# A change to a kernel

A Trainium2 kernel in raw Bass. Each change is traced through the code before it is run; then its result is given, and at the end why.

## The inputs

From the reference program:

~~~python
kernel_name = 'mk_hybrid_d2_jaxref_r8_5ebb2f'
~~~

The reference program's inputs, by name, type and shape:

~~~text
L0_attn_a_x: float32 [4, 512, 128]
L0_attn_a_w_qkv: float32 [128, 384]
L0_attn_a_b_qkv: float32 [384]
L0_attn_a_w_out: float32 [128, 128]
L0_attn_a_b_out: float32 [128]
L0_attn_a_w1_rpe: float32 [1, 32]
L0_attn_a_b1_rpe: float32 [32]
L0_attn_a_w2_rpe: float32 [32, 16]
L0_attn_a_b2_rpe: float32 [16]
L0_attn_b_Wq: float32 [128, 128]
L0_attn_b_Wk: float32 [128, 128]
L0_attn_b_Wv: float32 [128, 128]
L0_attn_b_Wo: float32 [128, 128]
L0_attn_b_bo: float32 [128]
L0_attn_b_gamma: float32 [128]
L0_attn_b_beta: float32 [128]
L0_ffn_gate_w: float32 [8, 128]
L0_ffn_w1: float32 [8, 128, 512]
L0_ffn_w2: float32 [8, 512, 128]
L1_attn_a_w_in: float32 [128, 512]
L1_attn_a_conv_w: float32 [256, 1, 4]
L1_attn_a_conv_b: float32 [256]
L1_attn_a_w_xproj: float32 [256, 32]
L1_attn_a_w_dt: float32 [256, 256]
L1_attn_a_b_dt: float32 [256]
L1_attn_a_A_log: float32 [256, 16]
L1_attn_a_D: float32 [256]
L1_attn_a_w_out: float32 [256, 128]
L1_attn_a_ln_g: float32 [128]
L1_attn_a_ln_b: float32 [128]
L1_attn_b_Wq: float32 [128, 128]
L1_attn_b_Wk: float32 [128, 128]
L1_attn_b_Wv: float32 [128, 128]
L1_attn_b_Wb: float32 [128, 4]
L1_attn_b_conv_q: float32 [128, 1, 4]
L1_attn_b_conv_k: float32 [128, 1, 4]
L1_attn_b_conv_v: float32 [128, 1, 4]
L1_attn_b_g: float32 [32]
L1_attn_b_Wo: float32 [128, 128]
L1_ffn_gate_weight: float32 [32, 128]
L1_ffn_gate_bias: float32 [32]
L1_ffn_w_gate: float32 [32, 128, 64]
L1_ffn_w_up: float32 [32, 128, 64]
L1_ffn_w_down: float32 [32, 64, 128]
L1_ffn_shared_w_gate: float32 [128, 64]
L1_ffn_shared_w_up: float32 [128, 64]
L1_ffn_shared_w_down: float32 [64, 128]
L1_ffn_anchor_w_gate: float32 [16, 128, 32]
L1_ffn_anchor_w_up: float32 [16, 128, 32]
L1_ffn_anchor_w_down: float32 [16, 32, 128]
~~~

## The kernel

This version passes the check below. Parts that the changes do not touch are left out, as marked.

~~~python
from contextlib import ExitStack
import concourse.bass as bass
from concourse import mybir
F32 = mybir.dt.float32
F32R = mybir.dt.float32r
BF16 = mybir.dt.bfloat16
I32 = mybir.dt.int32
ALU = mybir.AluOpType
ACT = mybir.ActivationFunctionType
AX_X = mybir.AxisListType.X
P = 128
B, T, D = 4, 512, 128
NT = B * T // P
TPB = T // P
LN_EPS = 1e-5
PHASES = [0, 1, 2, 3, 4, 5, 6, 7]
class Core:
    def __init__(self, nc, ctx):
# ... lines 19 to 21 left out
        self.xn = self.sb("xn", [P, NT, D])
        self.xnT = self.sb("xnT", [D, B * T])
        self.ident = self.sb("ident", [P, P])
        self.ident16 = self.sb("ident16", [P, P], BF16)
        self.eps = self.sb("eps", [P, 1])
        self.bank = [ctx.enter_context(nc.psum_tensor(f"bank{i}", [P, 512], F32)) for i in range(8)]
    def sb(self, name, shape, dt=F32, ctx=None):
        return (ctx or self.ctx).enter_context(self.nc.sbuf_tensor(name, shape, dt))
    def sem(self, name):
        s = self.nc.alloc_semaphore(name=name)
        self.own.append(s)
        return s
# ... lines 34 to 37 left out
class Link:
    def __init__(self, eng, sem, waited=None):
        self.eng, self.sem, self.n, self.base, self.waited = eng, sem, 0, 0, waited
    def __call__(self, ins):
        ins.then_inc(self.sem, 1)
        self.n += 1
        self.eng.wait_ge(self.sem, self.base + self.n)
        if self.waited is not None:
            self.eng.sem_inc(self.waited, 1)
    def start(self, i, per):
        self.first, self.n, self.base = self.n, 0, self.n + i * per
    def end(self, per, passes):
        assert self.n == per, (self.n, per)
        self.n, self.base = self.first + per * passes, 0
def bcast(ap, *dims):
    return bass.AP(ap.tensor, ap.offset, [ap.ap[0], *dims])
class Norm:
    def __init__(self, k, tag, ctx):
# ... lines 56 to 64 left out
        self.turned = k.sem(f"{tag}_turned")
        self.xnT_ready = k.sem(f"{tag}_xnT_ready")
    def statistics(self, dve, link, src):
        for j in range(NT):
            last = dve.bn_stats(self.stats[:, j, :], src[:, j, :])
# ... lines 70 to 73 left out
        dve.tensor_scalar(self.vare[:], self.mv[:, :, 1], LN_EPS, None, ALU.add).then_inc(self.var_ready, 1)
# ... lines 75 to 81 left out
    def normalise(self, dve, link):
        k = self.k
        dve.wait_ge(self.std_ready, 1)
        link(dve.reciprocal(self.rstd[:], self.std[:]))
        for j in range(NT):
            dve.tensor_scalar(k.xn[:, j, :], k.x[:, j, :], self.mv[:, j, 0:1], self.rstd[:, j:j + 1],
                              ALU.subtract, ALU.mult).then_inc(self.xn_ready, 1)
    def tensor(self, pe, src=None, ready=None):
        k = self.k
        src = k.xn if src is None else src
        ready = self.xn_ready if ready is None else ready
        for g in range(B):
            pe.wait_ge(ready, 4 * (g + 1))
            for j in range(4):
                last = pe.transpose(k.bank[g][:, j * P:(j + 1) * P], src[:, 4 * g + j, :], k.ident[:])
            last.then_inc(self.turned, 1)
    def scalar_copy(self, act):
        k = self.k
        for g in range(B):
            act.wait_ge(self.turned, g + 1)
            act.activation(k.xnT[:, g * T:(g + 1) * T], k.bank[g][:], ACT.Copy).then_inc(self.xnT_ready, 1)
def layer_attention(k, tag, w_qkv, b_qkv, w_out, b_out, w1_rpe, b1_rpe, w2_rpe, b2_rpe):
# ... lines 104 to 123 stand in the diff
            return k.sb(f"{tag}_{name}", shape, dt, ctx)
        def sem(name):
            return k.sem(f"{tag}_{name}")
        norm = Norm(k, tag, ctx)
        wqkv = sb("wqkv", [D, 3 * D])
        wout = sb("wout", [D, D])
        bqkv = sb("bqkv", [P, 3 * D])
        bout = sb("bout", [P, D])
        w1c = sb("w1c", [HID, 1])
# ... lines 133 to 169 stand in the diff
            sp.dma_start(w1c[:], w1_rpe.rearrange("a h -> h a"), allow_slow_non_contiguous=True).then_inc(loaded_r, 16)
            sp.dma_start(b1c[:], b1_rpe.rearrange("(h a) -> h a", a=1)).then_inc(loaded_r, 16)
            sp.dma_start(w2[:], w2_rpe).then_inc(loaded_r, 16)
            sp.dma_start(b2c[:], b2_rpe.rearrange("(h a) -> h a", a=1)).then_inc(loaded_r, 16)
            sp.dma_start(wqkv[:], w_qkv).then_inc(loaded_w, 16)
            sp.dma_start(bqkv[:], b_qkv.partition_broadcast(P)).then_inc(loaded_w, 16)
            sp.dma_start(wout[:], w_out).then_inc(loaded_w, 16)
# ... lines 177 to 292 stand in the diff
            for t in range(NT):
                dve.wait_ge(qkv_done, t + 1)
                ps = k.bank[4 + t % 4]
                dve.tensor_tensor(v[:, t, :], ps[:, 2 * D:3 * D], bqkv[:, 2 * D:3 * D], ALU.add)
                if t == 0:
# ... lines 298 to 334 stand in the diff
                xb = k.x[:, g * TPB:(g + 1) * TPB, :].rearrange("p j d -> p (j d)")
                dve.tensor_tensor(xb, xb, k.bank[4 + g][:], ALU.add).then_inc(added, 1)
        @block.tensor
        def _(pe):
            pe.wait_ge(act_order, 1)
# ... lines 340 to 407 stand in the diff
                last.then_inc(o_turned, 1)
            for g in range(B):
                pe.wait_ge(oT_ready, g + 1)
                for j in range(TPB):
                    last = pe.matmul(k.bank[4 + g][:, j * D:(j + 1) * D], oT[:, (g * TPB + j) * P:(g * TPB + j + 1) * P], wout[:], start=True, stop=True)
                last.then_inc(projected, 1)
def layer_moe_experts(k, tag, gate_w, w1, w2):
    nc = k.nc
    E, F = w1.shape[0], w1.shape[2]
    CAP = int(2.0 * T / E)
    FT = F // P
    OUT_BANKS = (6, 7, 3, 4)
    R = B * E
    assert CAP == P and CAP % 8 == 0 and E % 2 == 0 and FT == B
    with ExitStack() as ctx:
        def sb(name, shape, dt=F32):
            return k.sb(f"{tag}_{name}", shape, dt, ctx)
        def sem(name):
            return k.sem(f"{tag}_{name}")
# ... lines 427 to 432 left out
        table = sb("table", [P, 1])
# ... lines 434 to 436 left out
        rows = sb("rows", [R, 2, T])
# ... lines 438 to 441 left out
        slot = sb("slot", [R, T])
        slots = sb("slots", [P, E, NT])
# ... lines 444 to 446 left out
        left = sb("left", [P, NT, D])
        pick = sb("pick", [P, 2, NT, P], BF16)
        own = sb("own", [P, 2, NT])
        place = sb("place", [P, B, T])
# ... lines 451 to 455 left out
        loaded_w = [sem("loaded_w0"), sem("loaded_w1")]
        order, pool_order, number_made = sem("order"), sem("pool_order"), sem("number_made")
        gwT_turned, gwT_ready, logits_ready = sem("gwT_turned"), sem("gwT_ready"), sem("logits_ready")
        shifted, exped, probs_ready = sem("shifted"), sem("exped"), sem("probs_ready")
# ... lines 460 to 463 left out
        turned, place_ready, gate_ready = sem("pturned"), sem("place_ready"), sem("gate_ready")
# ... lines 465 to 467 left out
        def _(sp):
            sp.dma_start(gw[:], gate_w).then_inc(loaded_gw, 16)
            sp.sem_inc(w_used, 2)
            with sp.Fori(0, E // 2) as i:
                for s in range(2):
                    sp.wait_ge(w_used, i * 2 + s + 1)
                    sp.dma_start(w1s[:, s, :], w1[bass.ds(i * 2 + s, 1), :, :].rearrange("e d f -> d (e f)")).then_inc(loaded_w[s], 16)
                    sp.dma_start(w2s[:, s, :, :], w2[bass.ds(i * 2 + s, 1), :, :].rearrange("e (t p) d -> p (e t) d", p=P))\
                        .then_inc(loaded_w[s], 16)
        @block.gpsimd
        def _(pool):
            k.clear_past()
            pool.iota(number[:], [[1, P]], base=0, channel_multiplier=0, allow_small_or_imprecise_dtypes=True).then_inc(number_made, 1)
            pool.memset(ones[:], 1.0).then_inc(number_made, 1)
            pool.wait_ge(number_made, 2)
            pool.sem_inc(pick_used, 2)
            for i in range(2):
                pool.wait_ge(part_made, i + 1)
                pool.tensor_tensor(left[:], k.xn[:] if i == 0 else left[:], xpart[:, i, :, :], ALU.subtract).then_inc(part_taken, 1)
            pool.wait_ge(slots_ready, 1)
            with pool.Fori(0, E // 2) as i:
                for s in range(2):
                    pool.wait_ge(pick_used, i * 2 + s + 1)
                    pool.tensor_copy(own[:, s, :], slots[:, bass.ds(i * 2 + s, 1), :].rearrange("p e j -> p (e j)")).then_inc(own_ready, 1)
                    pool.wait_ge(own_ready, i * 2 + s + 1)
                    pool.sem_inc(own_seen, 1)
# ... lines 494 to 498 left out
        def _(act):
# ... lines 500 to 502 left out
            act.activation(xpart[:, 0, :, :], k.xn[:], ACT.Copy).then_inc(part_made, 1)
            act.wait_ge(shifted, 1)
            act.activation(probs[:], probs[:], ACT.Exp).then_inc(exped, 1)
            for i in range(2):
                act.wait_ge(part_taken, i + 1)
                act.activation(xpart[:, i + 1, :, :], left[:], ACT.Copy).then_inc(part_made, 1)
            act.activation(table[:], k.eps[:], ACT.Gelu)
            with act.Fori(0, E // 2) as i:
                for s in range(2):
# ... lines 512 to 514 left out
                    act.activation(xin[:], k.bank[0][:], ACT.Copy).then_inc(xin_copied, 1)
# ... lines 516 to 521 left out
        def _(dve):
            link = Link(dve, order)
            dve.sem_inc(gelu_done, 2)
            dve.sem_inc(out_added, B)
            dve.sem_inc(h_ready, 1)
            dve.sem_inc(y_done, 1)
            dve.sem_inc(y_ready, 1)
            dve.sem_inc(place_ready, 2)
# ... lines 530 to 535 left out
            dve.tensor_tensor(probs[:], logits, bcast(lmax[:, 0:1], (1, NT), (0, E)), ALU.subtract).then_inc(shifted, 1)
            dve.wait_ge(exped, 1)
            link(dve.tensor_reduce(psum_e[:], probs[:], AX_X, ALU.add))
            link(dve.reciprocal(prec[:], psum_e[:]))
            link(dve.tensor_tensor(probs[:], probs[:], bcast(prec[:, 0:1], (1, NT), (0, E)), ALU.mult))
# ... lines 541 to 543 left out
            link(dve.tensor_copy(rows[:, 0, :], k.bank[6][0:R, :]))
            for r in range(CAP // 8):
                link(dve.max(best[:], rows[:, r % 2, :]))
# ... lines 547 to 574 left out
        def _(pe):
# ... lines 576 to 604 left out
            def turn(e, s, n):
# ... lines 606 to 653 left out
def layer_linear_attention(k, tag, Wq, Wk, Wv, Wo, bo, gamma, beta):
    nc = k.nc
    with ExitStack() as ctx:
        def sb(name, shape, dt=F32):
            return k.sb(f"{tag}_{name}", shape, dt, ctx)
        def sem(name):
            return k.sem(f"{tag}_{name}")
# ... lines 661 to 683 left out
        loaded_w = sem("loaded_w")
        order, pool_order = sem("order"), sem("pool_order")
# ... lines 686 to 806 left out
def layer_scan(k, tag, w_in, conv_w, conv_b, w_xproj, w_dt, b_dt, A_log, Dskip, w_out, ln_g, ln_b):
    nc = k.nc
    DI, N = A_log.shape
# ... lines 810 to 814 left out
    with ExitStack() as ctx:
        def sb(name, shape, dt=F32):
            return k.sb(f"{tag}_{name}", shape, dt, ctx)
        def sem(name):
            return k.sem(f"{tag}_{name}")
# ... lines 820 to 846 left out
        loaded_w = sem("loaded_w")
        order, pool_order, act_order, waited = sem("order"), sem("pool_order"), sem("act_order"), sem("waited")
# ... lines 849 to 870 left out
        def _(pool):
# ... lines 872 to 875 left out
            for part in range(3):
                link(pool.affine_select(out=spread[:], in_=spread[:], compare_op=ALU.not_equal, fill=1.0, base=-2 * N * part,
                                        pattern=[[-1, 2 * N], [0, P]], channel_multiplier=1))
# ... lines 879 to 1079 left out
def layer_moe_tokens(k, tag, gate_weight, gate_bias, w_gate, w_up, w_down, s_gate, s_up, s_down, a_gate, a_up, a_down):
    nc = k.nc
    E, I = w_gate.shape[0], w_gate.shape[2]
    L, AI = a_gate.shape[0], a_gate.shape[2]
    SI = s_gate.shape[1]
    NG, TOPK, SCALE, ALPHA = 4, 6, 0.2, 0.1
# ... lines 1086 to 1092 left out
    STK = 3 * E + L
    with ExitStack() as ctx:
        def sb(name, shape, dt=F32):
            return k.sb(f"{tag}_{name}", shape, dt, ctx)
        def sem(name):
            return k.sem(f"{tag}_{name}")
# ... lines 1099 to 1111 left out
        score = sb("score", [P, NT, E])
# ... lines 1113 to 1133 left out
        rest = sb("rest", [P, NT, E])
        stack = sb("stack", [P, NT, STK], BF16)
# ... lines 1136 to 1142 left out
        loaded_gw, loaded_early, loaded_in, loaded_w = sem("loaded_gw"), sem("loaded_early"), sem("loaded_in"), sem("loaded_w")
        x_high_ready, x_low_ready, high_ready, low_ready = sem("x_high_ready"), sem("x_low_ready"), sem("high_ready"), sem("low_ready")
        early_done, early_kept, early_spread = sem("early_done"), sem("early_kept"), sem("early_spread")
        order, spread_made = sem("order"), sem("spread_made")
# ... lines 1147 to 1167 left out
        def _(pool):
# ... lines 1169 to 1174 left out
            for part in range(3):
                v = spread[:, 0:ET * P].rearrange("r (e i) -> r e i", i=I)
                link(pool.affine_select(out=v, in_=v, compare_op=ALU.not_equal, fill=1.0, base=-E * part,
                                        pattern=[[-1, E], [0, I]], channel_multiplier=1))
            v = spread[:, ET * P:].rearrange("r (e i) -> r e i", i=AI)
            link(pool.affine_select(out=v, in_=v, compare_op=ALU.not_equal, fill=1.0, base=-3 * E,
                                    pattern=[[-1, L], [0, AI]], channel_multiplier=1))
# ... lines 1182 to 1370 left out
def layer_delta(k, tag, Wq, Wk, Wv, Wb, conv_q, conv_k, conv_v, g, Wo):
    nc = k.nc
    H = Wb.shape[1]
    HD = D // H
    TAPS = conv_q.shape[2]
    CH = 64
    NCH = T // CH
    LEVELS = CH.bit_length() - 1
    with ExitStack() as ctx:
        def sb(name, shape, dt=F32):
            return k.sb(f"{tag}_{name}", shape, dt, ctx)
        def sem(name):
            return k.sem(f"{tag}_{name}")
# ... lines 1384 to 1413 left out
        qk = sb("qk", [P, B, NCH, B])
# ... lines 1415 to 1419 left out
        loaded_w = sem("loaded_w")
        order, pool_order = sem("order"), sem("pool_order")
# ... lines 1422 to 1427 left out
        cT_ready, x_done, x_ready, y_done, yT_done, m_ready, mT_ready = (sem("cT_ready"), sem("x_done"), sem("x_ready"), sem("y_done"),
                                                                          sem("yT_done"), sem("m_ready"), sem("mT_ready"))
        t_ready, wu_done, w_copied, u_copied = sem("t_ready"), sem("wu_done"), sem("w_copied"), sem("u_copied")
        qk_ready, qk_done, o_ready, osq_ready, on_done, oroot_ready, on_ready, out_done = (
# ... lines 1432 to 1447 left out
        def _(pool):
# ... lines 1449 to 1469 left out
            link(pool.affine_select(out=early[:], in_=early[:], compare_op=ALU.is_ge, fill=0.0, base=0,
                                    pattern=[[1, B], [0, NCH], [-1, B]], channel_multiplier=0))
# ... lines 1472 to 1482 left out
        def _(act):
# ... lines 1484 to 1507 left out
            for n in range(2 * B):
                act.wait_ge(n_turned, n + 1)
                dst = (kbn, vbn)[n // B]
# ... lines 1511 to 1526 left out
        def _(dve):
# ... lines 1528 to 1591 left out
            def first(ap):
# ... lines 1593 to 1602 left out
            for b in range(B):
                ov = o[:, b, :].rearrange("p (n c) -> p n c", c=CH)
# ... lines 1605 to 1792 left out
~~~

## The check

Each version is built for the chip and then run in the instruction-level simulator with its race detector on. The run must end, and the outputs must be finite and agree with the reference within bounds. A version can fail by a data race, a semaphore race, a deadlock, NaN or inf, wrong values, a read of memory that it has not written, or a refusal by the build. The simulator fills memory that was never written with NaN and refuses most reads of bytes that still belong to an earlier tile.

## Change 1, to the kernel above

~~~diff
--- before.py
+++ after.py
@@ -104,20 +104,19 @@
     nc = k.nc
     HID, H = w2_rpe.shape
     HD = D // H
-    HP = H // 2
     PARTS = 8
+    LIVE = 6 * HD
     SCALE = float(HD) ** -0.5
     SPAN = 2 * T
     WIDE = 2 * T - P
-    U = H * TPB
     GH = 4
     NG = H // GH
+    GROUPS = NG * B
     VW = 32
-    NN, NR, NV = 4, 4, 12
-    TURN, COPY = 2, 3
-    MIX = COPY + TPB
-    GROUP = GH * TPB
-    LEAVE, BACK, SCALE_O = MIX + GROUP, MIX + GROUP + 1, MIX + GROUP + 3
+    STEPS = 8
+    LAG = 11
+    LAST = GROUPS * STEPS
+    RING1, RING2, NPT, NSLOT = 3, 3, 8, 3
     PRODUCTS = [(0, 0), (0, 1), (1, 0), (1, 1), (0, 2), (2, 0)]
     with ExitStack() as ctx:
         def sb(name, shape, dt=F32):
@@ -133,37 +132,62 @@
         b1c = sb("b1c", [HID, 1])
         w2 = sb("w2", [HID, H])
         b2c = sb("b2c", [H, 1])
-        rel = sb("rel", [HID, SPAN])
-        mag = sb("mag", [HID, SPAN])
+        turn = sb("turn", [P, P])
+        ident_r = sb("ident_r", [P, P], F32R)
+        scratch = nc.dram_tensor(f"{tag}_scratch", [H, SPAN], F32)
+        scratch_high = nc.dram_tensor(f"{tag}_scratch_high", [H, SPAN], F32)
+        scratch_low = nc.dram_tensor(f"{tag}_scratch_low", [H, SPAN], F32)
+        table = sb("table", [P, 2, NT * 2 * D])
+        bias = table[:, :, 0:GH * WIDE].rearrange("p s (h w) -> p s h w", w=WIDE)
+        qk = table[:, 1, :].rearrange("p (t s d) -> p t s d", s=2, d=D)
+        bias_high = sb("bias_high", [P, 2, GH, WIDE], F32R)
+        bias_low = sb("bias_low", [P, 2, GH, WIDE], F32R)
+        curve_high = bias_high[0:H, 1, :, :].rearrange("p h w -> p (h w)")[:, 0:SPAN]
+        curve_low = bias_low[0:H, 1, :, :].rearrange("p h w -> p (h w)")[:, 0:SPAN]
+        v = k.xn
+        v1 = sb("v1", [P, 2, TPB, GH, VW])
+        rest = sb("rest", [P, 2, TPB, D])
+        part = sb("part", [P, 2, 3, NT, D], BF16)
+        stack = sb("stack", [P, NSLOT, 2, TPB, GH, PARTS, HD], BF16)
+        qkT = sb("qkT", [P, NSLOT, 2, 2, T], BF16)
+        qmT = sb("qmT", [P, 2, 2, T], BF16)
+        neg = sb("neg", [P, 2, T])
+        nmax = sb("nmax", [P, 2, 2, TPB, 2])
+        mrest = sb("mrest", [P, TPB, 2])
+        probT = sb("probT", [P, NPT, T])
+        rel = probT[0:HID, 0:2, :].rearrange("p a t -> p (a t)")
+        mag = probT[0:HID, 2:4, :].rearrange("p a t -> p (a t)")
         curve = rel[0:H]
-        bias = sb("bias", [P, H, WIDE])
-        scratch = nc.dram_tensor(f"{tag}_scratch", [H, SPAN], F32)
-        qk = sb("qk", [P, NT, 2, D])
-        v = k.xn
-        v1 = sb("v1", [P, TPB, H, VW])
-        rest = sb("rest", [P, 2, TPB, D])
-        part = sb("part", [P, 2, 3, TPB, D], BF16)
-        stack = sb("stack", [P, 2, TPB, H, PARTS, HD], BF16)
-        qkT = sb("qkT", [P, HP, 2, T], BF16)
-        neg = sb("neg", [P, NN, T])
-        nmax = sb("nmax", [P, NN, 1])
-        prob = sb("prob", [P, NR, T])
-        side = prob[0:HID, 0:2, :].rearrange("p a t -> p (a t)")
-        probT = sb("probT", [P, NV, T])
-        mixT = sb("mixT", [P, 2, GH, P])
-        rsum = sb("rsum", [P, GH, TPB])
+        xnR = probT[:, 4:8, :].rearrange("p a t -> p (a t)")
+        mixT = sb("mixT", [P, 2, T])
+        side = mixT[0:HID, :, :].rearrange("p a t -> p (a t)")
+        rsum = sb("rsum", [P, TPB, GH])
         o, oT = k.xn, k.xnT
-        loaded_w, loaded_r, loaded_bias = sem("loaded_w"), sem("loaded_r"), sem("loaded_bias")
-        waited, order, pool_order, act_order = sem("waited"), sem("order"), sem("pool_order"), sem("act_order")
-        rel_ready, curve_turned, curve_ready, curve_stored = sem("rel_ready"), sem("curve_turned"), sem("curve_ready"), sem("curve_stored")
+        loaded_w, loaded_r = sem("loaded_w"), sem("loaded_r")
+        loaded_bias, loaded_parts = [sem("loaded_bias0"), sem("loaded_bias1")], [sem("loaded_parts0"), sem("loaded_parts1")]
+        order, pool_order, act_order = sem("order"), sem("pool_order"), sem("act_order")
+        rel_ready, curve_turned, curve_ready, curve_split, curve_stored = (
+            sem("rel_ready"), sem("curve_turned"), sem("curve_ready"), sem("curve_split"), sem("curve_stored"))
+        turn_ready, ident_ready, reversed_done, xnR_ready = sem("turn_ready"), sem("ident_ready"), sem("reversed"), sem("xnR_ready")
         side_ready, logd = sem("side_ready"), sem("logd")
-        qkv_done, qkv_ready = sem("qkv_done"), sem("qkv_ready")
-        parts_made = sem("parts_made")
-        stacked, parts_turned, parts_ready = sem("stacked"), sem("parts_turned"), sem("parts_ready")
-        scored, biased, exped, prob_turned = sem("scored"), sem("biased"), sem("exped"), sem("prob_turned")
-        probT_ready = [sem("probT_by_act"), sem("probT_by_dve")]
-        mixed, mixT_ready, mix_back, o_ready, v1_ready = sem("mixed"), sem("mixT_ready"), sem("mix_back"), sem("o_ready"), sem("v1_ready")
+        qkv_done, qkv_ready, parts_made = sem("qkv_done"), sem("qkv_ready"), sem("parts_made")
+        stacked, v1_ready, turned, copied, m_ready = sem("stacked"), sem("v1_ready"), sem("parts_turned"), sem("copied"), sem("m_ready")
+        scored, biased, scored_back, exped = sem("scored"), sem("biased"), sem("scored_back"), sem("exped")
+        mixed, mixT_ready, mix_back, o_ready = sem("mixed"), sem("mixT_ready"), sem("mix_back"), sem("o_ready")
         o_turned, oT_ready, projected, added, x_ready = sem("o_turned"), sem("oT_ready"), sem("projected"), sem("added"), sem("x_ready")
+        FIRST, END = -STEPS, (GROUPS - 1) * STEPS + 2 * LAG + 1
+        turn_at = {}
+        for step in range(FIRST, END):
+            n, r = step // STEPS, step % STEPS
+            what = {1: (n - 1, 1, True), 3: (n + 1, 0, False), 5: (n, 0, True), 7: (n + 1, 1, False)}.get(r)
+            if what and 0 <= what[0] < GROUPS:
+                turn_at[step] = what
+        turn_place = {what: place for place, what in enumerate(turn_at.values())}
+        def turns_before(step):
+            return sum(at < step for at in turn_at)
+        def group_at(step, lag):
+            n, r = (step - lag) // STEPS, (step - lag) % STEPS
+            return n if r == 0 and 0 <= n < GROUPS else None
         block = ctx.enter_context(nc.Block())
         @block.sync
         def _(sp):
@@ -177,116 +201,138 @@
             sp.dma_start(bout[:], b_out.partition_broadcast(P)).then_inc(loaded_w, 16)
             sp.wait_ge(curve_ready, 2)
             sp.dma_start(scratch[:, :], curve).then_inc(curve_stored, 16)
-            sp.wait_ge(curve_stored, 16)
-            for h in range(0, H, 4):
-                src = bass.AP(scratch, h * SPAN, [[1, P], [SPAN, 4], [1, WIDE]])
-                sp.dma_start(bias[:, h:h + 4, :], src).then_inc(loaded_bias, 16)
-                sp.wait_ge(loaded_bias, 4 * h + 16)
+            sp.wait_ge(curve_split, 2)
+            sp.dma_start(scratch_high[:, :], curve_high.bitcast(F32)).then_inc(curve_stored, 16)
+            sp.dma_start(scratch_low[:, :], curve_low.bitcast(F32)).then_inc(curve_stored, 16)
+            sp.wait_ge(curve_stored, 48)
+            for g in range(NG):
+                if g == 1:
+                    sp.wait_ge(parts_made, 2 + B - 1)
+                if g >= 2:
+                    sp.wait_ge(biased, (g - 1) * B * 2 * STEPS)
+                src = [bass.AP(d, g * GH * SPAN, [[1, P], [SPAN, GH], [1, WIDE]]) for d in (scratch, scratch_high, scratch_low)]
+                sp.dma_start(bias[:, g % 2, :, :], src[0]).then_inc(loaded_bias[g % 2], 16)
+                if g >= 2:
+                    sp.wait_ge(scored_back, (g - 1) * B * 2 * STEPS)
+                sp.dma_start(bias_high[:, g % 2, :, :].bitcast(F32), src[1]).then_inc(loaded_parts[g % 2], 16)
+                sp.dma_start(bias_low[:, g % 2, :, :].bitcast(F32), src[2]).then_inc(loaded_parts[g % 2], 16)
         @block.gpsimd
         def _(pool):
             k.clear_past()
-            link = Link(pool, pool_order, waited)
-            pool.iota(rel[:], [[1, SPAN]], base=1 - T, channel_multiplier=0, allow_small_or_imprecise_dtypes=True).then_inc(rel_ready, 1)
+            link = Link(pool, pool_order)
+            pool.iota(rel, [[1, SPAN]], base=1 - T, channel_multiplier=0, allow_small_or_imprecise_dtypes=True).then_inc(rel_ready, 1)
+            link(pool.memset(turn[:], 0.0))
+            pool.affine_select(out=turn[:], in_=turn[:], compare_op=ALU.not_equal, fill=1.0, base=1 - P, pattern=[[1, P]], channel_multiplier=1)\
+                .then_inc(turn_ready, 1)
             link(pool.memset(stack[:], 0.0))
+            for slot in range(NSLOT):
+                link(pool.memset(stack[:, slot, 1, :, :, PARTS - 2:PARTS, 0], 1.0))
             link(pool.memset(v1[:], 0.0))
-            link(pool.memset(v1[:, :, :, HD:HD + 1], 1.0))
+            for slot in range(2):
+                link(pool.memset(v1[:, slot, :, :, HD:HD + 1], 1.0))
             pool.wait_ge(loaded_w, 64)
             pool.wait_ge(norm.xn_ready, NT)
             pool.tensor_tensor(k.x[:], k.x[:], bcast(bout[:, 0:1], (0, NT), (1, D)), ALU.add).then_inc(x_ready, 1)
-            pool.wait_ge(qkv_ready, NT)
-            pool.tensor_copy(v1[:, :, :, 0:HD], v[:, 0:TPB, :].rearrange("p j (h d) -> p j h d", d=HD)).then_inc(v1_ready, 1)
-            pool.wait_ge(stacked, 2)
-            with pool.Fori(0, B - 1) as b:
-                link.start(b, 2 * (2 * 3) + 1)
+            def split(b):
+                tiles = slice(b * TPB, (b + 1) * TPB)
+                pool.wait_ge(qkv_ready, (b + 1) * TPB)
                 for s in range(2):
                     whole, left = rest[:, 0, :, :], rest[:, 1, :, :]
-                    link(pool.tensor_copy(whole, qk[:, bass.ds(b * TPB + TPB, TPB), s, :]))
+                    link(pool.tensor_copy(whole, qk[:, tiles, s, :]))
                     for i in range(3):
-                        link(pool.tensor_copy(part[:, s, i, :, :], whole if i == 0 else left))
+                        last = pool.tensor_copy(part[:, s, i, tiles, :], whole if i == 0 else left)
+                        link(last)
                         if i < 2:
-                            link(pool.tensor_tensor(left, whole if i == 0 else left, part[:, s, i, :, :], ALU.subtract))
-                pool.wait_ge(parts_turned, b * HP + HP)
-                pool.sem_inc(waited, 1)
-                for s in range(2):
-                    for r, pair in enumerate(PRODUCTS):
-                        last = pool.tensor_copy(stack[:, s, :, :, r, :], part[:, s, pair[s], :, :].rearrange("p j (h d) -> p j h d", d=HD))
+                            link(pool.tensor_tensor(left, whole if i == 0 else left, part[:, s, i, tiles, :], ALU.subtract))
+                pool.sem_inc(parts_made, 1)
+            pool.wait_ge(parts_made, 2)
+            for n in range(GROUPS + 1):
+                if 0 < n < B:
+                    split(n)
+                if n < GROUPS:
+                    g, b = n // B, n % B
+                    tiles, columns = slice(b * TPB, (b + 1) * TPB), slice(g * GH * HD, (g + 1) * GH * HD)
+                    if n >= NSLOT:
+                        pool.wait_ge(turned, turn_place[n - NSLOT, 1, True] + 1)
+                    for s in range(2):
+                        for r, pair in enumerate(PRODUCTS):
+                            last = pool.tensor_copy(stack[:, n % NSLOT, s, :, :, r, :], part[:, s, pair[s], tiles, columns].rearrange("p j (h d) -> p j h d", d=HD))
                     last.then_inc(stacked, 1)
-                pool.wait_ge(mixed, b * H + H + NV // TPB)
-                pool.sem_inc(waited, 1)
-                link(pool.tensor_copy(v1[:, :, :, 0:HD], v[:, bass.ds(b * TPB + TPB, TPB), :].rearrange("p j (h d) -> p j h d", d=HD)))
-                pool.sem_inc(v1_ready, 1)
-                link.end(2 * (2 * 3) + 1, B - 1)
+                if n:
+                    g, b = (n - 1) // B, (n - 1) % B
+                    tiles, columns = slice(b * TPB, (b + 1) * TPB), slice(g * GH * HD, (g + 1) * GH * HD)
+                    pool.wait_ge(qkv_ready, (b + 1) * TPB)
+                    if n >= 3:
+                        pool.wait_ge(mixed, (n - 2) * TPB)
+                    pool.tensor_copy(v1[:, (n - 1) % 2, :, :, 0:HD], v[:, tiles, columns].rearrange("p j (h d) -> p j h d", d=HD)).then_inc(v1_ready, 1)
         @block.scalar
         def _(act):
             link = Link(act, act_order)
             norm.scalar_sqrt(act)
+            act.activation(ident_r[:], k.ident[:], ACT.Copy).then_inc(ident_ready, 1)
             act.wait_ge(side_ready, 1)
-            act.activation(mag[:], mag[:], ACT.Ln, bias=1.0).then_inc(logd, 1)
+            act.activation(mag, mag, ACT.Ln, bias=1.0).then_inc(logd, 1)
             act.wait_ge(side_ready, 2)
             act.wait_ge(loaded_r, 64)
-            link(act.activation(mag[:], mag[:], ACT.Relu, bias=b1c[:, 0:1], scale=w1c[:, 0:1]))
+            link(act.activation(mag, mag, ACT.Relu, bias=b1c[:, 0:1], scale=w1c[:, 0:1]))
             norm.scalar_copy(act)
             for i in range(2):
                 act.wait_ge(curve_turned, i + 1)
                 act.activation(curve[:, i * T:(i + 1) * T], k.bank[4 + i][0:H, :], ACT.Identity, bias=b2c[:, 0:1]).then_inc(curve_ready, 1)
-            act.wait_ge(pool_order, 1)
-            for s in range(2):
-                act.wait_ge(parts_made, s + 1)
-                for r, pair in enumerate(PRODUCTS):
-                    last = act.activation(stack[:, s, :, :, r, :], part[:, s, pair[s], :, :].rearrange("p j (h d) -> p j h d", d=HD), ACT.Copy)
-                last.then_inc(stacked, 1)
-            with act.Fori(0, B) as b:
-                def copy_parts(hp):
-                    act.wait_ge(parts_turned, b * HP + hp + 1)
-                    if hp == 0:
-                        act.wait_ge(scored, b * U + 1)
-                    act.activation(qkT[:, hp, :, :].rearrange("p s t -> p (s t)"), k.bank[6][:].bitcast(BF16), ACT.Copy).then_inc(parts_ready, 1)
-                copy_parts(0)
-                for step in range(U - GROUP + LEAVE + 1):
-                    if step % TPB == 2 and step // TPB + 1 < HP:
-                        copy_parts(step // TPB + 1)
-                    u = step - COPY
-                    if 0 <= u < U and u % 2 == 0:
-                        act.wait_ge(prob_turned, b * U + u + 1 + NR)
-                        act.wait_ge(mixed, b * H + u // TPB + 1)
-                        act.activation(probT[:, u % NV, :], k.bank[2 + u % 2][:], ACT.Copy).then_inc(probT_ready[0], 1)
-                    if step < U:
-                        u = step
-                        act.wait_ge(biased, b * U + u + 3)
-                        act.wait_ge(prob_turned, b * U + u + 1)
-                        act.activation(prob[:, u % NR, :], neg[:, u % NN, :], ACT.Exp, bias=nmax[:, u % NN, :], scale=-1.0).then_inc(exped, 1)
-                    g = (step - LEAVE) // GROUP
-                    if step >= LEAVE and (step - LEAVE) % GROUP == 0:
-                        act.wait_ge(mixed, b * H + (g + 1) * GH + NV // TPB)
-                        act.wait_ge(mix_back, b * NG + g + 1)
-                        act.activation(mixT[:, g % 2, :, :].rearrange("p h t -> p (h t)"), k.bank[4 + g % 2][:], ACT.Copy).then_inc(mixT_ready, 1)
+            act.wait_ge(curve_ready, 2)
+            act.activation(curve_high, curve, ACT.Copy).then_inc(curve_split, 1)
+            def copy_turn(step):
+                n, hp, maxima = turn_at[step]
+                act.wait_ge(turned, turn_place[turn_at[step]] + 1)
+                bank = k.bank[7][:].bitcast(BF16)
+                if maxima:
+                    act.activation(qmT[:, n % 2, hp, :], bank[:, 0:T], ACT.Copy).then_inc(copied, 1)
+                else:
+                    act.activation(qkT[:, n % NSLOT, hp, :, :].rearrange("p s t -> p (s t)"), bank, ACT.Copy).then_inc(copied, 1)
+            def exp(u):
+                act.wait_ge(scored_back, u + 1)
+                if u >= NPT:
+                    act.wait_ge(mixed, (u - NPT) // GH + 1)
+                act.activation(probT[:, u % NPT, :], k.bank[3 + u % RING2][:], ACT.Exp).then_inc(exped, 1)
+            for step in range(FIRST, END):
+                if step in turn_at:
+                    copy_turn(step)
+                if 0 <= step - LAG < LAST:
+                    exp(2 * (step - LAG))
+                    exp(2 * (step - LAG) + 1)
+                n = group_at(step, 2 * LAG - 1)
+                if n is not None:
+                    act.wait_ge(mixed, (n + 1) * TPB)
+                    if n >= 2:
+                        act.wait_ge(mix_back, n - 1)
+                    act.activation(mixT[:, n % 2, :], k.bank[6][:], ACT.Copy).then_inc(mixT_ready, 1)
             for g in range(B):
                 act.wait_ge(o_turned, g + 1)
                 act.activation(oT[:, g * T:(g + 1) * T], k.bank[g][:], ACT.Copy).then_inc(oT_ready, 1)
         @block.vector
         def _(dve):
             link = Link(dve, order)
-            for s, n in ((biased, 2), (exped, NN), (prob_turned, NR), (mixed, NV // TPB), (probT_ready[0], 1), (probT_ready[1], 1),
-                         (mixT_ready, 2), (mix_back, 2), (o_ready, 1), (parts_ready, 1), (scored, 1)):
-                dve.sem_inc(s, n)
             norm.statistics(dve, link, k.x)
             dve.wait_ge(rel_ready, 1)
-            dve.scalar_tensor_tensor(mag[:], rel[:], -1.0, rel[:], ALU.mult, ALU.max).then_inc(side_ready, 1)
-            link(dve.tensor_scalar(side, rel[:], 0.0, 2.0, ALU.is_ge, ALU.mult))
+            dve.scalar_tensor_tensor(mag, rel, -1.0, rel, ALU.mult, ALU.max).then_inc(side_ready, 1)
+            link(dve.tensor_scalar(side, rel, 0.0, 2.0, ALU.is_ge, ALU.mult))
             link(dve.tensor_scalar(side, side, -1.0, None, ALU.add))
             dve.wait_ge(logd, 1)
-            dve.tensor_tensor(mag[:], mag[:], side, ALU.mult).then_inc(side_ready, 1)
+            dve.tensor_tensor(mag, mag, side, ALU.mult).then_inc(side_ready, 1)
             norm.normalise(dve, link)
+            for g in range(B):
+                dve.wait_ge(reversed_done, g + 1)
+                dve.tensor_copy(xnR[:, g * T:(g + 1) * T], k.bank[4 + g][:]).then_inc(xnR_ready, 1)
             def split_first_batch():
                 dve.wait_ge(qkv_ready, TPB)
                 for s in range(2):
                     left = rest[:, s, :, :]
                     for i in range(3):
                         src = qk[:, 0:TPB, s, :] if i == 0 else left
-                        last = dve.tensor_copy(part[:, s, i, :, :], src)
+                        last = dve.tensor_copy(part[:, s, i, 0:TPB, :], src)
                         if i < 2:
                             link(last)
-                            link(dve.tensor_tensor(left, src, part[:, s, i, :, :], ALU.subtract))
+                            link(dve.tensor_tensor(left, src, part[:, s, i, 0:TPB, :], ALU.subtract))
                     last.then_inc(parts_made, 1)
             dve.wait_ge(loaded_w, 64)
             dve.wait_ge(norm.turned, B)
@@ -298,37 +344,50 @@
                     link(dve.tensor_scalar(bqkv[:, 0:D], bqkv[:, 0:D], SCALE, None, ALU.mult))
                 dve.scalar_tensor_tensor(qk[:, t, 0, :], ps[:, 0:D], SCALE, bqkv[:, 0:D], ALU.mult, ALU.add)
                 dve.tensor_tensor(qk[:, t, 1, :], ps[:, D:2 * D], bqkv[:, D:2 * D], ALU.add).then_inc(qkv_ready, 1)
+                if t == 0:
+                    dve.wait_ge(curve_split, 1)
+                    dve.tensor_tensor(curve_low, curve, curve_high.bitcast(F32), ALU.subtract).then_inc(curve_split, 1)
                 if t == TPB - 1:
                     split_first_batch()
-            with dve.Fori(0, B) as b:
-                link.start(b, NG)
-                for step in range(U - GROUP + SCALE_O + 1):
-                    u = step - COPY
-                    if 0 <= u < U and u % 2 == 1:
-                        dve.wait_ge(prob_turned, b * U + u + 1 + NR)
-                        dve.wait_ge(mixed, b * H + u // TPB + 1)
-                        dve.tensor_copy(probT[:, u % NV, :], k.bank[2 + u % 2][:]).then_inc(probT_ready[1], 1)
-                    if step < U:
-                        u = step
-                        h, j = u // TPB, u % TPB
-                        if j == 0 and h % 4 == 0:
-                            dve.wait_ge(loaded_bias, 4 * h + 16)
-                        dve.wait_ge(scored, b * U + u + 2)
-                        dve.wait_ge(exped, b * U + u + 1)
-                        dve.sem_inc(waited, 1)
-                        key0 = bias[:, h, T - 1 + j * P:T + j * P]
-                        keys_back = bcast(key0, (-1, T))
-                        dve.tensor_tensor_reduce(out=neg[:, u % NN, :], in0=k.bank[u % 2][:], in1=keys_back,
-                                                 scale=-1.0, scalar=3e38, op0=ALU.add, op1=ALU.min, accum_out=nmax[:, u % NN, :]).then_inc(biased, 1)
-                    if step >= SCALE_O and (step - SCALE_O) % GROUP == 0:
-                        g = (step - SCALE_O) // GROUP
-                        dve.wait_ge(mix_back, b * NG + g + 3)
-                        dve.sem_inc(waited, 1)
-                        ov = k.bank[7][:].rearrange("p (h j d) -> p h j d", j=TPB, d=VW)
-                        link(dve.reciprocal(rsum[:], ov[:, :, :, HD]))
-                        dst = o[:, bass.ds(b * TPB, TPB), g * GH * HD:(g + 1) * GH * HD].rearrange("p j (h d) -> p h j d", d=HD)
-                        dve.tensor_tensor(dst, ov[:, :, :, 0:HD], rsum[:].unsqueeze(3).to_broadcast([P, GH, TPB, HD]), ALU.mult).then_inc(o_ready, 1)
-                link.end(NG, B)
+            def reduce_max(u):
+                n, r, e = u // (2 * STEPS), u // 2 % STEPS, u % 2
+                hp, j = r // TPB, r % TPB
+                dve.wait_ge(scored, u + 1)
+                if u >= 2:
+                    dve.wait_ge(biased, u - 1)
+                first = bcast(bias[:, n // B % 2, 2 * hp + e, T - P + j * P:T - P + j * P + 1], (-P, TPB), (1, P))
+                dve.tensor_tensor_reduce(out=neg[:, u % 2, :].rearrange("p (c i) -> p c i", i=P), in0=k.bank[u % RING1][:].rearrange("p (c i) -> p c i", i=P),
+                                         in1=first, scale=-1.0, scalar=3e38, op0=ALU.add, op1=ALU.min,
+                                         accum_out=nmax[:, n % 2, hp, j, e:e + 1]).then_inc(biased, 1)
+            def lay_maxima(n, hp):
+                dve.wait_ge(biased, (2 * n + hp + 1) * STEPS)
+                if n or hp:
+                    dve.wait_ge(m_ready, 2 * n + hp)
+                src, slots = nmax[:, n % 2, hp, :, :], stack[:, n % NSLOT, 0, :, 2 * hp:2 * hp + 2, :, 0]
+                link(dve.tensor_copy(slots[:, :, :, PARTS - 2], src))
+                link(dve.tensor_tensor(mrest[:], src, slots[:, :, :, PARTS - 2], ALU.subtract))
+                dve.tensor_copy(slots[:, :, :, PARTS - 1], mrest[:]).then_inc(m_ready, 1)
+            for step in range(END):
+                n, r = step // STEPS, step % STEPS
+                if step < LAST:
+                    if r == 0 and n % B == 0:
+                        dve.wait_ge(loaded_bias[n // B % 2], 16 * (n // B // 2 + 1))
+                    if r == 0 and n >= 2:
+                        dve.wait_ge(m_ready, 2 * (n - 1))
+                    reduce_max(2 * step)
+                    reduce_max(2 * step + 1)
+                    if r % TPB == TPB - 1:
+                        lay_maxima(n, r // TPB)
+                n = group_at(step, 2 * LAG)
+                if n is not None:
+                    g, b = n // B, n % B
+                    dve.wait_ge(mix_back, n + 1)
+                    if n:
+                        dve.wait_ge(o_ready, n)
+                    ov = k.bank[7][:].rearrange("p (j h d) -> p j h d", h=GH, d=VW)
+                    link(dve.reciprocal(rsum[:], ov[:, :, :, HD]))
+                    dst = o[:, b * TPB:(b + 1) * TPB, g * GH * HD:(g + 1) * GH * HD].rearrange("p j (h d) -> p j h d", d=HD)
+                    dve.tensor_tensor(dst, ov[:, :, :, 0:HD], rsum[:].unsqueeze(3).to_broadcast([P, TPB, GH, HD]), ALU.mult).then_inc(o_ready, 1)
             dve.wait_ge(x_ready, 1)
             for g in range(B):
                 dve.wait_ge(projected, g + 1)
@@ -340,68 +399,99 @@
             for i in range(2):
                 pe.matmul(k.bank[4 + i][0:H, :], w2[:], mag[:, i * T:(i + 1) * T], start=True, stop=True).then_inc(curve_turned, 1)
             norm.tensor(pe)
+            pe.wait_ge(curve_ready, 2)
+            pe.wait_ge(turn_ready, 1)
+            for g in range(B):
+                for j in range(TPB):
+                    last = pe.matmul(k.bank[4 + g][:, j * P:(j + 1) * P], k.xn[:, g * TPB + j, :], turn[:], start=True, stop=True)
+                last.then_inc(reversed_done, 1)
             pe.wait_ge(loaded_w, 64)
-            pe.wait_ge(curve_ready, 2)
             for t in range(NT):
                 pe.wait_ge(norm.xnT_ready, t // TPB + 1)
+                pe.wait_ge(xnR_ready, max(t // TPB, min(t, 3)) + 1)
                 if t >= 4:
                     pe.wait_ge(qkv_ready, t - 3)
-                pe.matmul(k.bank[4 + t % 4][:, 0:3 * D], k.xnT[:, t * P:(t + 1) * P], wqkv[:], start=True, stop=True).then_inc(qkv_done, 1)
+                pe.matmul(k.bank[4 + t % 4][:, 0:D], k.xnT[:, t * P:(t + 1) * P], wqkv[:, 0:D], start=True, stop=True)
+                pe.matmul(k.bank[4 + t % 4][:, D:3 * D], xnR[:, t * P:(t + 1) * P], wqkv[:, D:3 * D], start=True, stop=True).then_inc(qkv_done, 1)
             pe.wait_ge(qkv_ready, NT)
-            with pe.Fori(0, B) as b:
-                def turn_parts(hp):
-                    pe.wait_ge(parts_ready, b * HP + hp + 1)
-                    bank = k.bank[6][:].bitcast(BF16)
-                    for s in range(2):
-                        for j in range(TPB):
-                            last = pe.transpose(bank[:, s * T + j * P:s * T + (j + 1) * P],
-                                                stack[:, s, j, 2 * hp:2 * hp + 2, :, :].rearrange("p h r d -> p (h r d)"), k.ident16[:])
-                    last.then_inc(parts_turned, 1)
-                pe.wait_ge(stacked, b * 2 + 2)
-                turn_parts(0)
-                for step in range(U - GROUP + BACK + 1):
-                    if step % TPB == 1 and step // TPB + 1 < HP:
-                        turn_parts(step // TPB + 1)
-                    if step < U:
-                        u = step
-                        h, j = u // TPB, u % TPB
-                        if j == 0:
-                            pe.wait_ge(parts_ready, b * HP + h // 2 + 2)
-                        pe.wait_ge(biased, b * U + u + 1)
-                        r = slice(64 * (h % 2), 64 * (h % 2) + 64)
-                        pe.matmul(k.bank[u % 2][:], qkT[r, h // 2, 0, j * P:(j + 1) * P], qkT[r, h // 2, 1, :], start=True, stop=True).then_inc(scored, 1)
-                    u = step - MIX
-                    if 0 <= u < U:
-                        h, c = u // TPB, u % TPB
-                        g = h // GH
-                        if c == 0:
-                            if h == 0:
-                                pe.wait_ge(v1_ready, b + 1)
-                            if h % GH == 0:
-                                pe.wait_ge(mixT_ready, b * NG + g + 1)
-                            for ready in probT_ready:
-                                pe.wait_ge(ready, b * (U // 2) + 2 * h + 3)
-                        for j in range(TPB):
-                            last = pe.matmul(k.bank[4 + g % 2][VW * j:VW * (j + 1), (h % GH) * P:(h % GH + 1) * P], v1[:, c, h, :],
-                                             probT[:, (h * TPB + j) % NV, c * P:(c + 1) * P], start=(c == 0), stop=(c == TPB - 1),
-                                             tile_position=(0, VW * j))
-                        if c == TPB - 1:
-                            last.then_inc(mixed, 1)
-                    u = step - TURN
-                    if 0 <= u < U:
-                        pe.wait_ge(exped, b * U + u + 1 + NN)
-                        pe.wait_ge(probT_ready[u % 2], b * (U // 2) + u // 2 + 1)
-                        for c in range(TPB):
-                            last = pe.transpose(k.bank[2 + u % 2][:, c * P:(c + 1) * P], prob[:, u % NR, c * P:(c + 1) * P], k.ident[:])
-                        last.then_inc(prob_turned, 1)
-                    if step >= BACK and (step - BACK) % GROUP == 0:
-                        g = (step - BACK) // GROUP
-                        pe.wait_ge(mixT_ready, b * NG + g + 3)
-                        pe.wait_ge(o_ready, b * NG + g + 1)
-                        for i in range(GH):
-                            last = pe.transpose(k.bank[7][:, i * P:(i + 1) * P], mixT[:, g % 2, i, :], k.ident[:])
-                        last.then_inc(mix_back, 1)
-            pe.wait_ge(o_ready, NG * B + 1)
+            pe.wait_ge(ident_ready, 1)
+            def turn_parts(step):
+                n, hp, maxima = turn_at[step]
+                place = turn_place[turn_at[step]]
+                if maxima:
+                    pe.wait_ge(m_ready, 2 * n + hp + 1)
+                else:
+                    pe.wait_ge(stacked, n + 1)
+                if place:
+                    pe.wait_ge(copied, place)
+                backs = sum(group_at(at, 2 * LAG) is not None for at in range(step))
+                if backs:
+                    pe.wait_ge(o_ready, backs)
+                bank = k.bank[7][:].bitcast(BF16)
+                for s in range(1 if maxima else 2):
+                    for j in range(TPB):
+                        last = pe.transpose(bank[:, s * T + j * P:s * T + (j + 1) * P],
+                                            stack[:, n % NSLOT, s, j, 2 * hp:2 * hp + 2, :, :].rearrange("p h r d -> p (h r d)"), k.ident16[:])
+                last.then_inc(turned, 1)
+            def score(step):
+                n, r = step // STEPS, step % STEPS
+                hp, j = r // TPB, r % TPB
+                if j == 0:
+                    pe.wait_ge(copied, turn_place[n, hp, False] + 1)
+                for e in range(2):
+                    u, rows = 2 * step + e, slice(64 * e, 64 * e + LIVE)
+                    if u >= RING1:
+                        pe.wait_ge(biased, u - RING1 + 1)
+                    pe.matmul(k.bank[u % RING1][:], qkT[rows, n % NSLOT, hp, 0, j * P:(j + 1) * P], qkT[rows, n % NSLOT, hp, 1, :],
+                              start=True, stop=True).then_inc(scored, 1)
+            def score_back(at):
+                n, r = at // STEPS, at % STEPS
+                c, hp = r // 2, r % 2
+                if r < 2:
+                    pe.wait_ge(copied, turn_place[n, hp, True] + 1)
+                if r == 0 and n % B == 0:
+                    pe.wait_ge(loaded_parts[n // B % 2], 32 * (n // B // 2 + 1))
+                for e in range(2):
+                    u, rows = 2 * at + e, slice(64 * e, 64 * (e + 1))
+                    if u >= RING2:
+                        pe.wait_ge(exped, u - RING2 + 1)
+                    pe.matmul(k.bank[3 + u % RING2][:], qkT[rows, n % NSLOT, hp, 1, c * P:(c + 1) * P], qmT[rows, n % 2, hp, :], start=True, stop=False)
+                for e in range(2):
+                    u, w0 = 2 * at + e, T - P - c * P
+                    pe.matmul(k.bank[3 + u % RING2][:], ident_r[:], bias_high[:, n // B % 2, 2 * hp + e, w0:w0 + T], start=False, stop=False)
+                    pe.matmul(k.bank[3 + u % RING2][:], ident_r[:], bias_low[:, n // B % 2, 2 * hp + e, w0:w0 + T], start=False, stop=True)\
+                        .then_inc(scored_back, 1)
+            def mix(n, c):
+                pe.wait_ge(exped, n * 2 * STEPS + GH * (c + 1))
+                if c == 0:
+                    pe.wait_ge(v1_ready, n + 1)
+                    if n:
+                        pe.wait_ge(mixT_ready, n)
+                for h in range(GH):
+                    last = pe.matmul(k.bank[6][VW * h:VW * (h + 1), :], v1[:, n % 2, c, h, :], probT[:, (n * 2 * STEPS + GH * c + h) % NPT, :],
+                                     start=(c == 0), stop=(c == TPB - 1), tile_position=(0, VW * h))
+                last.then_inc(mixed, 1)
+            for step in range(FIRST, END):
+                if 0 <= step < LAST:
+                    score(step)
+                if step in turn_at:
+                    turn_parts(step)
+                if 0 <= step - LAG < LAST:
+                    score_back(step - LAG)
+                for c in range(TPB):
+                    n = group_at(step, LAG + 3 + 2 * c)
+                    if n is not None:
+                        mix(n, c)
+                n = group_at(step, 2 * LAG)
+                if n is not None:
+                    pe.wait_ge(mixT_ready, n + 1)
+                    pe.wait_ge(copied, turns_before(step))
+                    if n:
+                        pe.wait_ge(o_ready, n)
+                    for j in range(TPB):
+                        last = pe.transpose(k.bank[7][:, j * P:(j + 1) * P], mixT[:, n % 2, j * P:(j + 1) * P], k.ident[:])
+                    last.then_inc(mix_back, 1)
+            pe.wait_ge(o_ready, GROUPS)
             for g in range(B):
                 for j in range(TPB):
                     last = pe.transpose(k.bank[g][:, j * P:(j + 1) * P], o[:, g * TPB + j, :], k.ident[:])
~~~

### Trace

1. Hunks in order.
- Constants: 16 groups (NG=4, B=4), 8 steps each, LAG 11, rings of 3 and 3, 8 probT slots, 3 stack slots.
- Buffers: `table` (bias, with qk in slot 1), f32r `bias_high/low` (curve parts in slot 1), `probT` aliased by rel, mag, xnR; `mixT` aliased by side.
- Sync: three scratches, two-slot bias loads.
- Pool: turn matrix, ones, split, stack, v1.
- Scalar: split, turn copies, exp straight from PSUM, mixT.
- Vector: xnR, curve_low, `reduce_max`, `lay_maxima`, output scaling.
- Tensor: reversed xn, scores in banks 0-2, transposed scores in 3-5, mix in 6, turns and backs in 7.

2. Shapes. A turn spans 2*8*HD partitions, so HD=8, H=16, LIVE=48, END=143. `GH * WIDE`=3584 fits 4096 words per table slot.

3. Space per partition: core 25344; weights 4096; turn and ident_r 1024; table 32768; bias parts 57344; v1 and rest 8192; part 24576; stack 12288; qkT 12288; qmT and neg 8192; probT 16384; mixT 4096. Total 206592 bytes. The Trainium skill's SBUF page leaves about 208 KiB, so about 6,200 remain. Norm statistics and small vectors visibly take about 1 KiB; that fits, with the left-out declarations unseen.

4. Is the reversal consistent? `turn` is 1 where i=127-p. `k.xn` times turn gives reversed tokens per tile, and `wqkv[:, D:3 * D]` makes both k and v from xnR. Key column (c,i) is token cP+127-i, so the curve index is p+T-P+jP-cP+i. `first` starts at T-P+jP with steps -P and 1: equal. Its ends are 0 and 895, inside WIDE=896. In `score_back`, row i and query q read i+T-P-cP+q, also equal, ending at 895.

5. Does the maximum reach exp? `nmax` is minus the row maximum. `lay_maxima` writes its high and low bf16 parts to parts 6 and 7 of q, d=0; k has 1.0 there from the memset. The first score uses rows 64e to 64e+48 and excludes them; `score_back` uses all 64. The softmax argument is right.

6. Aliases. exp(0) overwrites the curve in `probT`. It needs scored_back 1, hence `loaded_parts` 32, whose DMAs follow `curve_stored` 48 and `curve_split` 2. xnR and mag were read by earlier TensorE work. Side was consumed before side_ready 2. Bias slot 1 overwrites qk only after parts_made 5: two from Vector, three from Pool, each after linked reads. Closed.

7. Reloads. g=2 waits biased 64 and scored_back 64, exactly groups 0-3; g=3 waits 128. The waits on slot 0 are 16 and 32, for the parts 32 and 64. No later DMA can fill an earlier count, since it is issued only after those readers finish.

8. Early banks. Reversed matmuls wait curve_ready 2 for banks 4 and 5. qkv at t=0,1,2,3 waits xnR_ready 1,2,3,4, matching banks 4-7; t=4 waits qkv_ready 1. The two start matmuls in one bank are separate complete groups, so cleared bits do no harm.

9. Rings. u=3 waits biased 1 and reuses bank 0. For scores back, u=3 waits exped 1 and reuses bank 3. Within a group u is 16n+4c+2hp+e, equal to `GH * c + h` in mix. exp(8) waits mixed 1, the reader of slots 0-3; exp(255) waits mixed 62, the reader of slot 247.

10. Does PSUM accumulation hold? Each transposed score starts one bank and adds high and low bias before another start there. Four mix groups open in bank 6 lie in different quadrants. The PSUM page states that such groups are independent, so c=0 starts do not clear each other.

11. Turn steps: -5 is (0,0,False), -1 is (0,1,False), 5 is (0,0,True), 9 is (0,1,True). `score_back` needs the last at step 12. For n=15, the final maxima turn is step 129 and its use is 132. qkT slot n is overwritten by a turn at 8n-5; its old reader ended at 8n-6, before that turn on TensorE. qmT is rewritten from 8n+5 while old reads end at 8n+2.

12. Could bank 7 lose data? A turn waits `copied` at its place and o_ready for all earlier backs. A back at 8n+22 waits every previous copy. For n=0, the next turn at 23 waits o_ready 1, which Vector raises at step 22 after mix_back 1. Both directions are guarded.

13. Is there a wait cycle? TensorE step s needs Vector at s-1 for its first reductions, and that Vector step needs scores through s-1. `score_back` at s needs exp from Scalar step s-1. That exp's mixed index m is executed at 2m+14, at most s-2. mixT is copied at 8n+21 after mix(n,3) at 8n+20; mix(n+1,0) comes at 8n+22. Every edge points backwards in steps.

14. Pool. n=3 waits the (0,1,True) turn, place known at step 9, while its stack is needed at 19. v1 for group 2 waits mixed 4, reached at step 20, and is used at 30. Group 15 is laid at n=16. Pool's parts 0-5 and Vector's parts 6-7 are disjoint bytes, and Vector's write to a slot follows scores that follow its turns.

15. Same-engine Vector reuse. neg waits biased u-1; nmax waits m_ready 2(n-1); mrest waits the previous m_ready; rsum waits o_ready n. Output columns overwrite v only after mix_back, thus after v1 copied those same columns. mixT reuse waits mix_back n-1.

16. Dtypes. DMAs bitcast the f32r tiles to F32, so the DMA page's cast restriction is not met. ident_r, bias_high and bias_low are all f32r in their matmuls. How the builder treats f32r bytes landed by a DMA is not stated by the Trainium skill; no printed line refuses them. ident_r reads `k.ident`, whose setup is left out.

17. The riskiest new access is exp writing over the aliased curve; `sp.wait_ge(curve_stored, 48)` closes it. No race, cycle or index error appears, so the forecast is a pass, with residual doubt about f32r handling.

Verdict before the run: it passes the check (chance of passing: 77 in 100).

### Result

The version passed the check. It also gave the right result on a Trainium2 chip.

## Why change 1 passed

A near version deadlocked:

~~~text
DeadlockException: Deadlock detected!
simulate(): machine quiescent with 18 timeline(s) still parked — deadlock:
  core 0 I-101: parked on SemWait { wait: SyncWait { sync_type: semaphore, id: 129, ant_name: Some("la_parts_made"), wait_mode: sem_ge_imm, wait_value: Some(5), wait_reg: None }, receive_overhead_ns: 0 }
  core 0 I-1754: parked on SemWait { wait: SyncWait { sync_type: semaphore, id: 135, ant_name: Some("la_scored"), wait_mode: sem_ge_imm, wait_value: Some(41), wait_reg: None }, receive_overhead_ns: 11 }
[cut]
~~~

From that version to this one:

~~~diff
--- before.py
+++ after.py
@@ -247,19 +247,23 @@
                 pool.sem_inc(parts_made, 1)
             pool.wait_ge(parts_made, 2)
-            for n in range(GROUPS):
-                g, b = n // B, n % B
-                tiles, columns = slice(b * TPB, (b + 1) * TPB), slice(g * GH * HD, (g + 1) * GH * HD)
+            for n in range(GROUPS + 1):
                 if 0 < n < B:
                     split(n)
-                if n >= NSLOT:
-                    pool.wait_ge(turned, turn_place[n - NSLOT, 1, True] + 1)
-                for s in range(2):
-                    for r, pair in enumerate(PRODUCTS):
-                        last = pool.tensor_copy(stack[:, n % NSLOT, s, :, :, r, :], part[:, s, pair[s], tiles, columns].rearrange("p j (h d) -> p j h d", d=HD))
-                last.then_inc(stacked, 1)
-                pool.wait_ge(qkv_ready, (b + 1) * TPB)
-                if n >= 2:
-                    pool.wait_ge(mixed, (n - 1) * TPB)
-                pool.tensor_copy(v1[:, n % 2, :, :, 0:HD], v[:, tiles, columns].rearrange("p j (h d) -> p j h d", d=HD)).then_inc(v1_ready, 1)
+                if n < GROUPS:
+                    g, b = n // B, n % B
+                    tiles, columns = slice(b * TPB, (b + 1) * TPB), slice(g * GH * HD, (g + 1) * GH * HD)
+                    if n >= NSLOT:
+                        pool.wait_ge(turned, turn_place[n - NSLOT, 1, True] + 1)
+                    for s in range(2):
+                        for r, pair in enumerate(PRODUCTS):
+                            last = pool.tensor_copy(stack[:, n % NSLOT, s, :, :, r, :], part[:, s, pair[s], tiles, columns].rearrange("p j (h d) -> p j h d", d=HD))
+                    last.then_inc(stacked, 1)
+                if n:
+                    g, b = (n - 1) // B, (n - 1) % B
+                    tiles, columns = slice(b * TPB, (b + 1) * TPB), slice(g * GH * HD, (g + 1) * GH * HD)
+                    pool.wait_ge(qkv_ready, (b + 1) * TPB)
+                    if n >= 3:
+                        pool.wait_ge(mixed, (n - 2) * TPB)
+                    pool.tensor_copy(v1[:, (n - 1) % 2, :, :, 0:HD], v[:, tiles, columns].rearrange("p j (h d) -> p j h d", d=HD)).then_inc(v1_ready, 1)
         @block.scalar
         def _(act):
~~~

The tightest place is the Pool's order between filling a stack slot and reusing a v1 slot. TensorE turns group n+1's stack at step 8n+3 and waits `stacked`; `mix(n - 2, 3)` runs at step 8n+4.

The near version's Pool, at n=2, waited `pool.wait_ge(mixed, (n - 1) * TPB)`, that is `mixed` 4, before it laid stack 3. `mixed` 4 comes at step 20. TensorE's turn (3, 0, False) at step 19 waits `stacked` 4, which the Pool raises only at n=3, so neither moves.

The message fits: 40 scores are done when TensorE reaches the turn of step 19, and a wait for `la_scored` 41 is the Vector reduction u=40. `la_parts_made` 5 is the sync engine's wait before bias group 1; its fifth increment comes from `split(3)`, behind the Pool's wait. The Pool and TensorE parks are not in the printed part of the message; that pair follows from the code.

The passing version lays stack n first, then v1 for n-1 under `pool.wait_ge(mixed, (n - 2) * TPB)`. That count is met at step 8n-4, before stack n+1 is needed at 8n+3, and v1 for n-1 is read first at 8n+6. The count still covers group n-3, the slot's last reader. The deciding rule, from the code: each queue waits in program order, so no wait may depend on work behind it.

The trace in hindsight. The forecast was right. Step 14 holds the deciding numbers (stack 3 needed at step 19, `mixed` 4 reached at 20), but it checks one case and does not state that laying the stack before that wait is what breaks the cycle. Step 17 names the curve alias as riskiest, not this.

In step 13, "at most s-2" holds with s the TensorE step: exp(8) runs at Scalar step 15, so s is 16, and `mixed` 1 is done at step 14. "Every edge points backwards in steps" is false: `exp` waits `scored_back` of its own step. No cycle follows from it.

The build, simulator and chip results settle the f32r doubt of step 16. Step 3 rested on left-out declarations for its margin, and step 16 on the left-out setup of `k.ident`.

To carry over. When a helper engine fills two rings for a software pipeline, compare, for a middle trip, the consumer step that meets each of its waits with the step that first needs whatever it produces after that wait; here one step's difference decided between a cycle and a pass.
